# A change to a kernel

A Trainium2 kernel in raw Bass for eight cores. Each change is traced through the code before it is run; then its result is given, and at the end why.

## The inputs

From the reference program:

~~~python
kernel_name = 'mk_sandwich_d1_jaxref_2048_308333'
def setup_inputs(seed: int = 0):
    np.random.seed(seed)
    _w = jnp.asarray
    def _L0_attn_setup():
        import jax, jax.numpy as jnp
        import numpy as np
        B, S, DM = (2, 2048, 2048)
        H, KVH, HD = (16, 4, 128)
        REP = H // KVH
        ROPE_BASE = 10000.0
        EPS = 1e-06
        def _rope_tables(seq_len, dim):
            inv_freq = 1.0 / ROPE_BASE ** (jnp.arange(0, dim, 2, dtype=jnp.float32) / dim)
            t = jnp.arange(seq_len, dtype=jnp.float32)
            freqs = jnp.outer(t, inv_freq)
            emb = jnp.concatenate([freqs, freqs], -1)
            return (jnp.cos(emb), jnp.sin(emb))
        def _rotate_half(x):
            d = x.shape[-1] // 2
            return jnp.concatenate([-x[..., d:], x[..., :d]], axis=-1)
        key = jax.random.key(seed)
        k0, k1, k2, k3, k4 = jax.random.split(key, 5)
        w = lambda k, o, i: jax.random.normal(k, (o, i), jnp.float32) * (1.0 / np.sqrt(i))
        return {'x': jax.random.normal(k0, (B, S, DM), jnp.float32), 'Wq': w(k1, H * HD, DM), 'Wk': w(k2, KVH * HD, DM), 'Wv': w(k3, KVH * HD, DM), 'Wo': w(k4, DM, H * HD)}
    _L0_attn_in = _L0_attn_setup()
    def _L0_ffn_setup():
        import jax, jax.numpy as jnp
        import numpy as np
        EPS = 1e-08
        def _quantize(w):
            gamma = jnp.mean(jnp.abs(w))
            return jnp.clip(jnp.round(w / (gamma + EPS)), -1.0, 1.0)
        def _bitlinear(x, w):
            return jnp.matmul(x, _quantize(w).T)
        key = jax.random.key(seed)
        k1, k2, k3, k4 = jax.random.split(key, 4)
        d, h = (2048, 5632)
        x = jax.random.normal(k1, (4, 2048, d), dtype=jnp.float32)
        w1 = jax.random.normal(k2, (h, d), dtype=jnp.float32)
        w2 = jax.random.normal(k3, (h, d), dtype=jnp.float32)
        w3 = jax.random.normal(k4, (d, h), dtype=jnp.float32)
        return {'x': x, 'w1': w1, 'w2': w2, 'w3': w3}
    _L0_ffn_in = _L0_ffn_setup()
    _d = {
        "L0_attn_x": _L0_attn_in["x"],
        "L0_attn_Wq": _L0_attn_in["Wq"],
        "L0_attn_Wk": _L0_attn_in["Wk"],
        "L0_attn_Wv": _L0_attn_in["Wv"],
        "L0_attn_Wo": _L0_attn_in["Wo"],
        "L0_ffn_w1": _L0_ffn_in["w1"],
        "L0_ffn_w2": _L0_ffn_in["w2"],
        "L0_ffn_w3": _L0_ffn_in["w3"],
    }
    _x0 = _d["L0_attn_x"]
    _d["L0_attn_x"] = jax.random.normal(jax.random.fold_in(jax.random.key(seed), 1), (8, 2048, 2048), dtype=_x0.dtype)
    del _x0
    return _d
~~~

## The kernel

This version passes the check below. Parts that the changes do not touch are left out, as marked.

~~~python
import numpy as np
import ml_dtypes
from contextlib import ExitStack
import concourse.bass as bass
import concourse.mybir as mybir
from concourse.bass_utils import run_bass_kernel_spmd
from concourse.alu_op_type import AluOpType as OP
F32 = mybir.dt.float32
BF16 = mybir.dt.bfloat16
FP8 = mybir.dt.float8e4
AF = mybir.ActivationFunctionType
AXL = mybir.AxisListType
BF = ml_dtypes.bfloat16
S, D, HD = 2048, 2048, 128
NT = 16
HFF = 5632
NHC = HFF // 128
NW = HFF * D
# ... lines 19 to 26 stand in the diff
KF = 131072
VT = 147456
RING = 163840
WB = 180224
CS = 188416
# ... lines 32 to 41 stand in the diff
OD = 40960
class Pieces:
    def __init__(self):
        self.rows = []
        self.at = {}
# ... lines 47 to 53 stand in the diff
            self.at.setdefault(place, []).append(n)
            tot[eng] += 1
            self.cnt.append(dict(tot))
            if kind != "gam":
                self.cast[(kind, idx)] = tot[eng]
        def gamma(place, engs):
            for e in engs:
                k = next(gam, None)
                if k is not None:
                    put(place, e, "gam", k)
# ... lines 64 to 69 left out
        for r in range(NU):
# ... lines 71 to 73 left out
            elif 29 <= r < 33:
                strip = 4 + r - 29
            elif 45 <= r < 49:
                strip = 8 + r - 45
            elif 56 <= r < 60:
                strip = 12 + r - 56
            if strip is not None:
                put(("u", r), "A", "wq", 2 * strip)
                put(("u", r), "A", "wq", 2 * strip + 1)
            elif r >= 68:
# ... lines 84 to 95 stand in the diff
PC = Pieces()
NPC = len(PC.rows)
NRA, NRD = PC.cnt[-1]["A"], PC.cnt[-1]["D"]
def q_unit(r):
    if r < 16:
        return r % 4, r // 4
# ... lines 102 to 140 stand in the diff
            self.prev.append(last[sl])
            last[sl] = n
        self.n = {row: n for n, row in enumerate(self.rows)}
        self.signs, c = {}, 0
        for row in self.rows:
            if row[0] in "qw":
                c += 1
                self.signs[row] = c
SC = Strips()
def build_nc():
    nc = bass.Bass("TRN2", target_bir_lowering=False)
    def ext(name, shape, dt=F32):
        return nc.dram_tensor(name, shape, dt, kind="ExternalInput").ap()
# ... lines 154 to 157 left out
    w1s = ext("w1s", [NHC, 128, 2048])
    w2s = ext("w2s", [NHC, 128, 2048])
    w3s = ext("w3s", [NHC, 128, 2048])
    cosd = ext("cosd", [128, S], BF16)
    sind = ext("sind", [128, S], BF16)
# ... lines 163 to 168 stand in the diff
        psa = ctx.enter_context(nc.psum_tensor("psa", [128, 2048], F32))
        psb = ctx.enter_context(nc.psum_tensor("psb", [128, 2048], F32))
        arena = big[:]
        def sem(name):
            return ctx.enter_context(nc.semaphore(name))
        def f32(off, cols):
            return arena[:, off // 4:off // 4 + cols]
        def b16(off, cols):
            return arena[:, off // 4:off // 4 + cols // 2].bitcast(BF16)
        def f8(off, cols):
            return arena[:, off // 4:off // 4 + cols // 4].bitcast(FP8)
        def bank(k, c0=0, n=512):
            t = psa if k < 4 else psb
            return t[:, 512 * (k % 4) + c0:512 * (k % 4) + c0 + n]
        def bank16(k):
            return bank(k).bitcast(BF16)
        def after(eng, s, n):
            if n > 0:
                eng.wait_ge(s, n)
        q_all = b16(Q0, 16 * S).rearrange("p (h t) -> p h t", t=S)
# ... lines 189 to 198 left out
        qb = [b16(TMP + 3072 + 1024 * n, 512) for n in range(2)]
# ... lines 200 to 206 left out
        gcol = f32(FIX + 1024, 220)
        onesf = f32(FIX + 1904, 128)
# ... lines 209 to 216 left out
        gsum = col[:, 16:19]
        thr = col[:, 20:26]
# ... lines 219 to 229 stand in the diff
                b16(HID1, NHC * 256).rearrange("p (h t) -> p h t", t=256)]
        x1d = [f32(X1D + 8192 * n, 2048) for n in range(2)]
        od = [f32(OD + 8192 * n, 2048) for n in range(2)]
        def strip(g, h):
            if g == 3:
                return b16([WB, WB + 4096, KF, KF + 4096][h], 2048)
            return b16(49152 + 4096 * h, 2048)
        def unit_strip(r):
            return strip(None if r < 16 else (r - 16) // 16, r % 4)
        def qchunk(g, i):
            return q_all[:, 4 * g:4 * g + 4, 128 * i:128 * i + 128]
# ... lines 241 to 246 left out
        r_act, r_dve = sem("ring_act"), sem("ring_dve")
        setup = sem("setup")
        a_bn, a_stat, a_ln, a_rstd = sem("a_bn"), sem("a_stat"), sem("a_ln"), sem("a_rstd")
        a_xn, a_tr, a_xnt = sem("a_xn"), sem("a_tr"), sem("a_xnt")
        a_pv, a_v = sem("a_pv"), sem("a_v")
        a_p, a_qb, a_cs, a_rot = sem("a_p"), sem("a_qb"), sem("a_cs"), sem("a_rot")
        a_exp, a_min, a_fin = sem("a_exp"), sem("a_min"), sem("a_fin")
        t_s, t_m, t_nd, t_ln, t_x = sem("t_s"), sem("t_m"), sem("t_nd"), sem("t_ln"), sem("t_x")
        t_o, t_sc, t_st = sem("t_o"), sem("t_sc"), sem("t_st")
        t_kt, t_ke = sem("t_kt"), sem("t_ke")
        xr_ld = [sem(f"xr_ld{n}") for n in range(2)]
        x1_st = [sem(f"x1_st{n}") for n in range(2)]
        b_u, b_cp, b_bn, b_st1, b_ln1 = sem("b_u"), sem("b_cp"), sem("b_bn"), sem("b_st1"), sem("b_ln1")
        b_r1, b_nm, b_xb, b_x1 = sem("b_r1"), sem("b_nm"), sem("b_xb"), sem("b_x1")
# ... lines 261 to 269 stand in the diff
        x1_ld = [sem(f"x1_ld{n}") for n in range(2)]
# ... lines 271 to 280 stand in the diff
            return 4 if t == NT - 1 else 1
        ND = [sum(parts(t) for t in range(k)) for k in range(NT + 1)]
        block = ctx.enter_context(nc.Block())
        @block.sync
        def _(sp):
            def load_piece(n):
                _, kind, k = PC.rows[n]
                if kind == "wv":
                    src = wv[k]
                elif kind == "wk":
                    src = wqk[k // 2, k % 2]
                elif kind == "wq":
                    src = wqk[4 + k // 2, k % 2]
                elif kind == "wo":
                    src = wo[k // 2, k % 2]
                else:
                    w = w1s if k < 88 else w2s
                    src = w[(k % 88) // 2, :, 1024 * (k % 2):1024 * (k % 2) + 1024]
# ... lines 299 to 307 left out
            sp.dma_start(out=cst_t, in_=cst).then_inc(c_ld, 16)
            load_pieces(("x", 0))
            sp.wait_ge(a_xn, 9)
            sp.dma_start(out=cos_t, in_=cosd).then_inc(cs_ld, 16)
            sp.dma_start(out=sin_t, in_=sind).then_inc(cs_ld, 16)
            for i in range(1, NT):
# ... lines 314 to 316 left out
            for n in range(4):
                load_pieces(("t", n))
# ... lines 319 to 327 stand in the diff
                if p is None:
# ... lines 329 to 351 stand in the diff
                sp.dma_start(out=x1d[t % 2], in_=x1s[128 * t:128 * t + 128, :]).then_inc(x1_ld[t % 2], 16)
# ... lines 353 to 359 stand in the diff
            load_x1(0)
            sp.dma_start(out=hbuf[1], in_=hids[1]).then_inc(h_ld[1], 16)
            load_x1(1)
            for t in range(2, NT):
                if t % 2 == 0 and t + 2 < NT:
                    sp.wait_ge(d_u, 4 * t)
                    sp.dma_start(out=hbuf[(t // 2 + 1) % 2], in_=hids[t // 2 + 1]).then_inc(
                        h_ld[(t // 2 + 1) % 2], 16)
                load_x1(t)
            sp.wait_ge(y_st[0], 16 * 8)
            sp.wait_ge(y_st[1], 16 * (7 + 4))
        @block.gpsimd
        def _(pool):
            for i in range(NT):
                if 1 <= i < 4:
                    pool.wait_ge(r_act, (2, 4, 6)[i - 1])
                after(pool, a_xn, i - 3)
# ... lines 377 to 380 left out
            for i in range(NT):
                pool.wait_ge(b_x1, i + 1)
                pool.dma_start(out=x1s[128 * i:128 * i + 128, :], in_=ob[i % 2]).then_inc(x1_st[i % 2], 16)
# ... lines 384 to 393 stand in the diff
                    pool.wait_ge(d_y, ND[t] + k + 1)
                    pool.dma_start(out=y[128 * t:128 * t + 128, n * k:n * k + n],
                                   in_=od[t % 2][:, n * k:n * k + n]).then_inc(y_st[t % 2], 16)
        @block.tensor
        def _(pe):
            def transposes(src, banks, s, first_wait):
                for half in range(2):
                    first_wait(half)
                    for k in range(8):
                        d = 8 * half + k
                        mm = pe.transpose(bank16(banks[half])[:, 128 * k:128 * k + 128],
# ... lines 405 to 510 left out
            for n in range(7):
# ... lines 512 to 527 left out
                for oc in oc_at[n]:
                    pe.wait_ge(r_act, PC.cast[("wo", 2 * oc + 1)])
                    for b in ([0, 3], [0, 1, 3])[n] if n < 2 else range(4):
                        mm = wo_mm(0, oc, b, b)
# ... lines 532 to 541 left out
            for i in range(1, NT):
# ... lines 543 to 545 left out
                for b in range(4):
                    u = 4 * i + b
                    after(pe, b_cp, u - 5)
                    for oc in range(16):
                        mm = wo_mm(i, oc, b, u)
                    mm.then_inc(b_u, 1)
# ... lines 552 to 610 stand in the diff
                                mm.then_inc(d_u, 1)
                    continue
# ... lines 613 to 615 left out
                if t == 1:
                    pe.wait_ge(c_hid, 4 * NHC)
                for b in range(4):
                    after(pe, d_cp, 4 * (t - 2) + b + 1)
                    for hc in range(NHC):
                        mm = ffn2_mm(t, b, hc)
                    mm.then_inc(d_u, 1)
        @block.scalar
        def _(act):
            def use_pieces(place, lo=0, hi=9):
                for n in PC.of(place, "A")[lo:hi]:
                    _, kind, k = PC.rows[n]
                    act.wait_ge(r_ld[n % 4], 16 * (n // 4 + 1))
                    src = ring[n % 4]
# ... lines 630 to 632 left out
                    if kind == "wv":
                        dst = wvb[:, 1024 * k:1024 * k + 1024]
                    elif kind == "wk":
                        dst = strip(None, k // 2)[:, 1024 * (k % 2):1024 * (k % 2) + 1024]
# ... lines 637 to 722 left out
            def evict2(i):
                for half in range(2):
                    act.wait_ge(b_tr, 2 * i + half + 1)
                    act.copy(q_all[:, 8 * half:8 * half + 8, 128 * i:128 * i + 128],
                             hv(bank16(((5, 6) if i < 15 else (3, 7))[half]))).then_inc(b_xnt, 1)
            def signs(row):
                kind, k = row
                n = SC.n[row]
                c = SC.signs[row]
# ... lines 732 to 751 stand in the diff
                act.activation(sb, src, AF.Sign, bias=thr[:, 2 * w + 1:2 * w + 2]).then_inc(c_sgn, 1)
            for b in range(4):
                copy_o(0, b)
            use_pieces(("b", 0))
            for i in range(1, NT + 1):
# ... lines 757 to 760 left out
                if i < NT:
                    copy_o(i, 0)
                    copy_o(i, 1)
                rstd_x1(i - 1)
                if i < NT:
# ... lines 766 to 807 stand in the diff
                act.activation(lnv[0], mv[0][:, 1:2], AF.Ln, bias=eps_ln4).then_inc(d_ln, 1)
                act.wait_ge(d_ln, t + 1)
# ... lines 810 to 827 left out
        def _(dve):
# ... lines 829 to 930 left out
            def threshold(w, bk, n):
                dve.wait_ge(g_mm, n)
                dve.tensor_scalar(thr[:, 2 * w:2 * w + 1], bank(bk, 0, 1), 0.5 / NW, 0.5 * EPS_Q,
                                  OP.mult, OP.add)
                dve.tensor_scalar(thr[:, 2 * w + 1:2 * w + 2], bank(bk, 0, 1), -0.5 / NW, -0.5 * EPS_Q,
                                  OP.mult, OP.add).then_inc(g_thr, 1)
            def norm2(i):
                dve.wait_ge(b_r2, i + 1)
                if i >= 2:
                    dve.wait_ge(b_tr, 2 * (i - 1))
                else:
                    dve.wait_ge(a_p, NU)
                dve.tensor_scalar(xnb[i % 2], ob[i % 2], mv2[:, 0:1], rstd2,
                                  OP.subtract, OP.mult).then_inc(b_xn, 1)
            for b in range(3):
# ... lines 946 to 952 stand in the diff
                neg_mean(i - 1)
                x1_tile(i - 1)
# ... lines 955 to 1018 stand in the diff
            def finish(t):
# ... lines 1020 to 1022 left out
                dve.tensor_scalar(nmr, mv[0][:, 0:1], rstd[0], -1.0, OP.mult, OP.mult).then_inc(d_nm, 1)
                n = D // parts(t)
                for k in range(parts(t)):
                    dve.wait_ge(d_xb, ND[t] + k + 1)
                    dve.scalar_tensor_tensor(od[t % 2][:, n * k:n * k + n], od[t % 2][:, n * k:n * k + n],
                                             rstd[0], x1d[t % 2][:, n * k:n * k + n],
                                             OP.mult, OP.add).then_inc(d_y, 1)
# ... lines 1030 to 1073 left out
~~~

## The check

Each version is built for the chip and then run in the instruction-level simulator with its race detector on. The run must end, and the outputs must be finite and agree with the reference within bounds. A version can fail by a data race, a semaphore race, a deadlock, NaN or inf, wrong values, a read of memory that it has not written, or a refusal by the build. The simulator fills memory that was never written with NaN and refuses most reads of bytes that still belong to an earlier tile.

## Change 1, to the kernel above

~~~diff
--- before.py
+++ after.py
@@ -19,8 +19,7 @@
 EPS_LN, EPS_ATT, EPS_Q = 1e-5, 1e-6, 1e-8
 NU = 80
 LAG = 22
-NA = 11
-NW2A = 28
+NPAIR = 44
 ARENA_F32 = 52984
 Q0 = 0
 XN = 65536
@@ -32,10 +31,17 @@
 TMP = 196608
 FIX = 208896
 W3Q = 65536
-HIDO = 155648
-QS = 188416
-SB = 200704
-SIG = 204800
+TX = 65536
+GATE = 114688
+PU = KF + 6144
+WS1 = KF
+QS1 = VT
+HIDO = VT + 8192
+QS0 = 188416
+WS0 = 196608
+EARLY = 196608
+W3T = 202752
+SB = 204800
 HID0 = 163840
 HID1 = 0
 X1D = 24576
@@ -47,7 +53,7 @@
         self.cnt = []
         self.cast = {}
         tot = {"A": 0, "D": 0}
-        gam = iter(range(88 + 2 * NW2A))
+        gam = iter(range(176))
         def put(place, eng, kind, idx):
             n = len(self.rows)
             self.rows.append((eng, kind, idx))
@@ -84,12 +90,12 @@
                 put(("u", r), "A", "wo", 2 * (r - 68))
                 put(("u", r), "A", "wo", 2 * (r - 68) + 1)
             else:
-                gamma(("u", r), "AD")
+                gamma(("u", r), "ADA" if r >= 33 and r % 2 else "AD")
         for n in range(4):
             put(("t", n), "A", "wo", 24 + 2 * n)
             put(("t", n), "A", "wo", 25 + 2 * n)
         for i in range(NT):
-            gamma(("b", i), "ADAD" if i < 2 else "ADA")
+            gamma(("b", i), "ADAD")
         assert next(gam, None) is None
     def of(self, place, eng):
         return [n for n in self.at.get(place, []) if self.rows[n][0] == eng]
@@ -102,39 +108,49 @@
     return 4 + 4 * ((r - 16) // 16) + r % 4, (r // 4) % 4
 def upd_count(j):
     return 15 * (j // 16) + min(j % 16 + 1, 15)
-SEQ = ([2 * h for h in range(NA)] + [2 * h + 1 for h in range(NA)] + list(range(2 * NA, 2 * NHC)))
-POS = {s: p for p, s in enumerate(SEQ)}
-UNITS = [(0, 0), (0, 1), (0, 2), (2, 0), (2, 1), (2, 2), (0, 3), (2, 3)]
-for _s in SEQ[2:]:
-    UNITS += [(_s, _t) for _t in range(4)]
-UIDX = {u: n for n, u in enumerate(UNITS)}
-GATES = [(s // 2, t) for s, t in UNITS if s % 2 == 0]
-GIDX = {g: n for n, g in enumerate(GATES)}
-def unit_bank(s, tb):
-    return 4 * ((s // 2 if s // 2 < NA else s) % 2) + tb
-PREV_USER = {}
-_last = {}
-for _u in UNITS:
-    PREV_USER[_u] = _last.get(unit_bank(*_u))
-    _last[unit_bank(*_u)] = _u
-NG2 = NHC - NW2A
-G2_AT = {p: [NW2A + 2 * p, NW2A + 2 * p + 1] for p in range(NG2 // 2)}
-G3_AT = {p: [k for k in range(3 * (p - 8) // 2, 3 * (p - 7) // 2) if k < NHC] for p in range(8, 40)}
-P_G2, P_G3 = 9, 40
-Q3_AT = {p: [p - 42] for p in range(42, 42 + NHC)}
+PLAIN = [(0, 0), (0, 1), (0, 2), (1, 0), (1, 1), (1, 2), (0, 3), (1, 3)]
+ORDER = [(1, 0), (6, 0), (5, 0), (1, 1), (6, 1), (5, 1), (7, 0), (2, 0), (4, 0), (7, 1), (3, 0),
+         (2, 1), (4, 1), (3, 1)]
+OUTS = [(1, 2), (0, 0), (1, 0), (1, 3), (0, 2), (0, 1), (1, 1), (0, 3)]
+BANKS = {1: 0, 2: 0, 6: 1, 7: 1, 5: 2, 3: 2, 4: 3}
+NCU = 8 + 14 * (NPAIR - 1)
+def strip_of(p):
+    return (p // 2) % 2, 2 * (p // 4) + p % 2
+def done_u(m, prod, j):
+    return 8 + 14 * (m - 1) + ORDER.index((prod, j)) + 1
+def end_u(m):
+    return 8 + 14 * m
+def nth(m, j):
+    return 2 * (m - 1) + j + 1
+def hid_n(m, k, tb):
+    return 8 * ((m - 1) // 2) + OUTS.index((k, tb)) + 1
+def sig_n(m, k, tb):
+    return 8 * (m // 2 - 1) + OUTS.index((k, tb)) + 1
+G3_AT, Q3_AT = {}, {}
+_k = 0
+for _m in range(1, 19):
+    G3_AT[_m] = list(range(_k, min(_k + (2 if _m % 2 else 3), NHC)))
+    _k += len(G3_AT[_m])
+P_G3 = 19
+for _m in range(20, 42):
+    Q3_AT[_m] = [2 * (_m - 20), 2 * (_m - 20) + 1]
+G3_NTH, _c = {}, {0: 0, 1: 0}
+for _m in G3_AT:
+    for _k in G3_AT[_m]:
+        _c[_m % 2] += 1
+        G3_NTH[_k] = (_m % 2, _c[_m % 2])
 class Strips:
     def __init__(self):
-        self.rows = [("q", 0), ("q", 1), ("q", 2), ("q", 3)]
-        for p in range(2 * NHC):
-            self.rows += [("h", k) for k in G2_AT.get(p, [])]
-            self.rows += [("g", k) for k in G3_AT.get(p, [])]
-            self.rows += [("w", k) for k in Q3_AT.get(p + 1, [])]
-            if p + 4 < 2 * NHC:
-                self.rows.append(("q", p + 4))
+        self.rows = [("q", p) for p in range(4)]
+        for m in range(1, NPAIR):
+            if m + 1 < NPAIR:
+                self.rows += [("q", 2 * m + 2), ("q", 2 * m + 3)]
+            self.rows += [("g", k) for k in G3_AT.get(m, [])]
+            self.rows += [("w", k) for k in Q3_AT.get(m, [])]
         self.slot, self.use, self.prev = [], [], []
-        seen, last = [0, 0, 0], [None, None, None]
+        seen, last = [0] * 4, [None] * 4
         for n in range(len(self.rows)):
-            sl = n % 2 if n < 4 else (n - 2) % 3
+            sl = 3 if n < 2 else (n - 2) % 3
             seen[sl] += 1
             self.slot.append(sl)
             self.use.append(seen[sl])
@@ -163,6 +179,7 @@
     cst = ext("cst", [128, 512], BF16)
     y = nc.dram_tensor("y", [S, D], F32, kind="ExternalOutput").ap()
     x1s = nc.dram_tensor("x1s", [S, D], F32, kind="Internal").ap()
+    w3f = nc.dram_tensor("w3f", [NHC, 128, 2048], FP8, kind="Internal").ap()
     hids = nc.dram_tensor("hids", [8, 128, NHC, 256], BF16, kind="Internal").ap()
     with ExitStack() as ctx:
         big = ctx.enter_context(nc.sbuf_tensor("arena", [128, ARENA_F32], F32))
@@ -219,11 +236,17 @@
         wo_t = b16(XN, 16 * 2048).rearrange("p (c o) -> p c o", o=2048)
         ob = [f32(KF + 8192 * n, 2048) for n in range(2)]
         xr = [f32(VT + 8192 * n, 2048) for n in range(2)]
-        cring = [f32(RING + 8192 * n, 2048) for n in range(3)]
-        qst = [b16(QS + 4096 * n, 2048) for n in range(3)]
+        cring = [f32(RING + 8192 * n, 2048) for n in range(3)] + [f32(EARLY, 2048)]
+        qop = [[b16(q + 4096 * k, 2048) for k in range(2)] for q in (QS0, QS1)]
+        wsum = [[b16(w + 2048 * k, 1024) for k in range(3)] for w in (WS0, WS1)]
         sb = b16(SB, 2048)
-        sig = [f32(SIG + 2048 * n, 512) for n in range(2)]
-        gate = [f32(W3Q + 8192 * n, 2048) for n in range(NA)]
+        w3t = f8(W3T, 2048)
+        tx = {k: b16(TX + 16384 * n, 8192).rearrange("p (d t) -> p d t", t=1024)
+              for n, k in enumerate((1, 2, 4))}
+        gate = [[f32(GATE + 2048 * (4 * k + tb), 512) for tb in range(4)] for k in range(2)]
+        p1 = [f32(PU + 2048 * j, 512) for j in range(2)]
+        u2 = [f32(PU + 4096 + 2048 * j, 512) for j in range(2)]
+        u3 = f32(PU + 8192, 512)
         hout = [b16(HIDO + 4096 * n, 2048) for n in range(2)]
         w3q = f8(W3Q, NHC * 2048).rearrange("p (h o) -> p h o", o=2048)
         hbuf = [b16(HID0, NHC * 256).rearrange("p (h t) -> p h t", t=256),
@@ -261,9 +284,16 @@
         b_bn2, b_st2, b_ln2, b_r2 = sem("b_bn2"), sem("b_st2"), sem("b_ln2"), sem("b_r2")
         b_xn, b_tr, b_xnt = sem("b_xn"), sem("b_tr"), sem("b_xnt")
         g_sum, g_mm, g_thr = sem("g_sum"), sem("g_mm"), sem("g_thr")
-        s_ld = [sem(f"strip_ld{n}") for n in range(3)]
-        c_sgn, c_q, c_g2, c_g3 = sem("c_sgn"), sem("c_q"), sem("c_g2"), sem("c_g3")
-        c_u, c_sig, c_hid = sem("c_u"), sem("c_sig"), sem("c_hid")
+        s_ld = [sem(f"strip_ld{n}") for n in range(4)]
+        c_sgn, c_q = sem("c_sgn"), sem("c_q")
+        c_g3 = [sem("c_g3_dve"), sem("c_g3_act")]
+        c_u, c_sig0, c_sig, c_hid = sem("c_u"), sem("c_sig0"), sem("c_sig"), sem("c_hid")
+        s_t = sem("s_t")
+        s_p1, s_u2, s_u3 = sem("s_p1"), sem("s_u2"), sem("s_u3")
+        s_c22, s_c21, s_c12 = sem("s_c22"), sem("s_c21"), sem("s_c12")
+        w_s1, w_s2, c_w = sem("w_s1"), sem("w_s2"), sem("c_w")
+        w_st = sem("w3_st")
+        w_ld = [sem(f"w3_ld{n}") for n in range(6)]
         h_st = [sem(f"hid_st{n}") for n in range(2)]
         h_ld = [sem(f"hid_ld{n}") for n in range(2)]
         h_first = sem("hid_first")
@@ -271,10 +301,6 @@
         d_u, d_cp, d_bn, d_st, d_ln = sem("d_u"), sem("d_cp"), sem("d_bn"), sem("d_st"), sem("d_ln")
         d_r, d_nm, d_xb, d_y = sem("d_r"), sem("d_nm"), sem("d_xb"), sem("d_y")
         y_st = [sem(f"y_st{n}") for n in range(2)]
-        def gate_tile(hc, tb):
-            if hc < NA:
-                return gate[hc][:, 512 * tb:512 * tb + 512]
-            return sig[(4 * hc + tb) % 2]
         BR = [0, 1, 2, 7, 3, 4]
         PB = [1, 2, 0]
         def parts(t):
@@ -319,9 +345,8 @@
             def load_strip(n):
                 kind, k = SC.rows[n]
                 if kind == "q":
-                    src = (w1s if SEQ[k] % 2 == 0 else w2s)[SEQ[k] // 2]
-                elif kind == "h":
-                    src = w2s[k]
+                    w, hc = strip_of(k)
+                    src = (w1s, w2s)[w][hc]
                 else:
                     src = w3s[k]
                 p = SC.prev[n]
@@ -329,23 +354,29 @@
                     if SC.slot[n] < 2:
                         sp.wait_ge(r_act, NRA)
                         sp.wait_ge(r_dve, NRD)
+                    elif SC.slot[n] == 2:
+                        sp.wait_ge(b_tr, 32)
                     else:
-                        sp.wait_ge(b_tr, 32)
-                elif SC.rows[p][0] == "h":
-                    sp.wait_ge(c_g2, SC.rows[p][1] - NW2A + 1)
+                        sp.wait_ge(b_u, 8)
+                        sp.wait_ge(b_cp, 8)
                 elif SC.rows[p][0] == "g":
-                    sp.wait_ge(c_g3, SC.rows[p][1] + 1)
+                    who, c = G3_NTH[SC.rows[p][1]]
+                    sp.wait_ge(c_g3[who], c)
                 else:
                     sp.wait_ge(c_sgn, SC.signs[SC.rows[p]])
                 sl = SC.slot[n]
                 sp.dma_start(out=cring[sl], in_=src).then_inc(s_ld[sl], 16)
             for i in range(NT):
+                if i == 9:
+                    load_strip(0)
+                if i == 14:
+                    load_strip(1)
                 load_pieces(("b", i))
-            for n in range(len(SC.rows)):
+            for n in range(2, len(SC.rows)):
                 load_strip(n)
             def load_x1(t):
                 if t < 2:
-                    sp.wait_ge(c_u, len(UNITS))
+                    sp.wait_ge(c_u, NCU)
                     sp.wait_ge(x1_st[t], 128)
                 else:
                     sp.wait_ge(d_y, ND[t - 1])
@@ -353,7 +384,21 @@
             sp.wait_ge(h_st[0], 16 * 20)
             sp.wait_ge(h_st[1], 16 * 20)
             sp.wait_ge(c_sgn, 2 * NHC + NHC)
+            sp.wait_ge(c_g3[0], 44 - 18)
+            sp.wait_ge(c_g3[1], 18)
             sp.dma_start(out=hbuf[0][:, 0:40], in_=hids[0, :, 0:40]).then_inc(h_first, 16)
+            def load_w3(n, lo, hi):
+                sp.dma_start(out=w3q[:, lo:hi], in_=w3f[lo:hi].rearrange("h p o -> p h o")).then_inc(w_ld[n], 16)
+            sp.wait_ge(w_st, 16 * NHC)
+            sp.wait_ge(c_u, done_u(NPAIR - 1, 5, 1))
+            load_w3(0, 0, 8)
+            load_w3(1, 8, 16)
+            sp.wait_ge(c_u, done_u(NPAIR - 1, 4, 1))
+            load_w3(2, 16, 24)
+            sp.wait_ge(c_u, NCU)
+            sp.wait_ge(c_hid, 4 * NHC)
+            for n in range(3, 6):
+                load_w3(n, 8 * n, min(8 * n + 8, NHC))
             sp.wait_ge(h_st[0], 16 * 22)
             sp.wait_ge(h_st[1], 16 * 22)
             sp.dma_start(out=hbuf[0][:, 40:44], in_=hids[0, :, 40:44]).then_inc(h_ld[0], 16)
@@ -384,10 +429,22 @@
                 if i + 2 < NT:
                     pool.dma_start(out=xr[i % 2], in_=x0[128 * (i + 2):128 * (i + 3), :]).then_inc(
                         xr_ld[i % 2], 16)
-            for hc in range(NHC):
-                pool.wait_ge(c_hid, 4 * hc + 4)
+            def store_hid(m, k):
+                hc = 2 * (m // 2) + k
+                pool.wait_ge(c_hid, max(hid_n(m, k, tb) for tb in range(4)))
                 pool.dma_start(out=hids[:, :, hc, :].rearrange("a p t -> p a t"),
-                               in_=hout[hc % 2].rearrange("p (a t) -> p a t", t=256)).then_inc(h_st[hc % 2], 16)
+                               in_=hout[k].rearrange("p (a t) -> p a t", t=256)).then_inc(h_st[k], 16)
+            def store_w3(k):
+                pool.wait_ge(c_q, SC.signs[("w", k)])
+                pool.dma_start(out=w3f[k], in_=w3t).then_inc(w_st, 16)
+            for m in range(1, NPAIR + 1):
+                if m >= 2 and (m - 1) % 2 == 1:
+                    store_hid(m - 1, 1)
+                    store_hid(m - 1, 0)
+                for k in Q3_AT.get(m - 1, [])[1:]:
+                    store_w3(k)
+                for k in Q3_AT.get(m, [])[:1]:
+                    store_w3(k)
             for t in range(NT):
                 n = D // parts(t)
                 for k in range(parts(t)):
@@ -552,59 +609,94 @@
                 if i == 1:
                     pe.wait_ge(t_x, 64)
                     pe.wait_ge(t_st, 60)
-                if i == 13:
-                    pe.wait_ge(b_xnt, 24)
+                if i == 10:
+                    pe.wait_ge(b_xnt, 18)
                     pe.wait_ge(g_sum, 1)
                     pe.matmul(bank(5, 0, 1), onesf, gsum[:, 0:1], start=True, stop=True).then_inc(g_mm, 1)
                     pe.wait_ge(g_thr, 1)
                 t2(i - 1, (5, 6))
-            for s, tb in UNITS:
-                p = POS[s]
-                if (s, tb) == (2, 1):
+            def sum_mm(bk, w):
+                pe.wait_ge(g_sum, w + 1)
+                pe.matmul(bank(bk, 0, 1), onesf, gsum[:, w:w + 1], start=True, stop=True).then_inc(g_mm, 1)
+            for k, tb in PLAIN:
+                if (k, tb) == (0, 0):
+                    pe.wait_ge(b_xnt, 24)
+                if (k, tb) == (0, 1):
+                    pe.wait_ge(b_xnt, 30)
+                    sum_mm(5, 1)
+                if (k, tb) == (1, 1):
                     t2(15, (3, 7))
-                if (s, tb) == (0, 0):
-                    pe.wait_ge(b_xnt, 24)
-                if (s, tb) == (2, 1):
-                    pe.wait_ge(b_xnt, 30)
-                if (s, tb) == (0, 3):
+                    pe.wait_ge(g_thr, 2)
+                if (k, tb) == (0, 3):
                     pe.wait_ge(b_xnt, 32)
-                if s == 0 and tb < 3:
+                if k == 0 and tb < 3:
                     pe.wait_ge(b_cp, 61 + tb)
                 if tb == 0:
-                    pe.wait_ge(c_q, SC.signs[("q", p)])
-                prev = PREV_USER[(s, tb)]
-                if prev is not None:
-                    if prev[0] % 2 == 0:
-                        pe.wait_ge(c_sig, GIDX[(prev[0] // 2, tb)] + 1)
-                    else:
-                        pe.wait_ge(c_hid, 4 * (prev[0] // 2) + tb + 1)
-                if p == P_G2 and tb == 2:
-                    pe.wait_ge(c_sig, GIDX[(p - 1, 0)] + 1)
-                    pe.wait_ge(g_sum, 2)
-                    pe.matmul(bank(0, 0, 1), onesf, gsum[:, 1:2], start=True, stop=True).then_inc(g_mm, 1)
-                if p == P_G2 + 1 and tb == 0:
-                    pe.wait_ge(g_thr, 2)
-                if p == P_G3 and tb == 2:
-                    pe.wait_ge(c_hid, 4 * (p // 2 - 1) + 1)
-                    pe.wait_ge(g_sum, 3)
-                    pe.matmul(bank(4, 0, 1), onesf, gsum[:, 2:3], start=True, stop=True).then_inc(g_mm, 1)
-                if p == P_G3 + 1 and tb == 0:
-                    pe.wait_ge(g_thr, 3)
+                    pe.wait_ge(c_q, k + 1)
                 for d in range(16):
-                    mm = pe.matmul(bank(unit_bank(s, tb)), qst[p % 3][:, 128 * d:128 * d + 128],
+                    mm = pe.matmul(bank(4 * k + tb), qop[0][k][:, 128 * d:128 * d + 128],
                                    q_all[:, d, 512 * tb:512 * tb + 512], start=(d == 0), stop=(d == 15))
                 mm.then_inc(c_u, 1)
+            def weights(m, prod):
+                qa, qb = qop[m % 2]
+                s1, s2, s4 = wsum[m % 2]
+                return {1: qa[:, 0:1024], 2: qa[:, 1024:2048], 3: s4, 4: qb[:, 1024:2048], 5: s1, 6: s2,
+                        7: qb[:, 0:1024]}[prod]
+            def tokens(prod, j, d):
+                if prod in (4, 5, 6):
+                    return tx[{5: 1, 6: 2, 4: 4}[prod]][:, d, 512 * j:512 * j + 512]
+                c = 512 * j + (1024 if prod in (3, 7) else 0)
+                return q_all[:, d + (8 if prod in (2, 3) else 0), c:c + 512]
+            def bank_free(m, prod, j):
+                first = {1: (j, 0), 6: (j, 1), 5: (j, 2), 4: (j, 3)}
+                if prod == 2:
+                    pe.wait_ge(s_p1, nth(m, j))
+                elif prod == 7:
+                    pe.wait_ge(s_u2, nth(m, j))
+                elif prod == 3:
+                    pe.wait_ge(s_c22, nth(m, j))
+                elif m == 1:
+                    pe.wait_ge(c_sig0, PLAIN.index(first[prod]) + 1)
+                elif prod == 1 and m % 2 == 0:
+                    pe.wait_ge(c_hid, hid_n(m - 1, 0, j))
+                elif prod == 1:
+                    pe.wait_ge(c_sig, sig_n(m - 1, 0, j))
+                elif prod == 6:
+                    pe.wait_ge(s_u3, nth(m - 1, j))
+                elif prod == 5:
+                    pe.wait_ge(s_c12, nth(m - 1, j))
+                else:
+                    pe.wait_ge(s_c21, nth(m - 1, j))
+            t_need = {(5, 0): 1, (6, 0): 2, (4, 0): 3, (5, 1): 4, (6, 1): 5, (4, 1): 6, (7, 0): 7, (7, 1): 8}
+            for m in range(1, NPAIR):
+                pe.wait_ge(c_w, 2 * m)
+                if m == P_G3:
+                    pe.wait_ge(s_c21, nth(m - 1, 0))
+                    sum_mm(3, 2)
+                    pe.wait_ge(g_thr, 3)
+                for prod, j in ORDER:
+                    bank_free(m, prod, j)
+                    if m == 1 and (prod, j) in t_need:
+                        pe.wait_ge(s_t, t_need[(prod, j)])
+                    w = weights(m, prod)
+                    for d in range(8):
+                        mm = pe.matmul(bank(4 * j + BANKS[prod]), w[:, 128 * d:128 * d + 128], tokens(prod, j, d),
+                                       start=(d == 0 and prod in (1, 4, 5, 6)),
+                                       stop=(d == 7 and prod in (2, 3, 4, 7)), skip_group_check=True)
+                    mm.then_inc(c_u, 1)
             def ffn2_mm(t, b, hc):
                 return pe.matmul(bank(4 * (t % 2) + b), hbuf[(t // 2) % 2][:, hc, 128 * (t % 2):128 * (t % 2) + 128],
                                  w3q[:, hc, 512 * b:512 * b + 512], start=(hc == 0), stop=(hc == NHC - 1))
             for t in range(NT):
                 if t == 0:
-                    pe.wait_ge(c_sig, 4 * NHC)
-                    pe.wait_ge(c_q, 3 * NHC)
+                    pe.wait_ge(c_hid, hid_n(NPAIR - 1, 0, 2))
+                    pe.wait_ge(s_c21, nth(NPAIR - 1, 0))
                     pe.wait_ge(h_first, 16)
                     for hc in range(NHC):
                         if hc == 40:
                             pe.wait_ge(h_ld[0], 16)
+                        if hc % 8 == 0:
+                            pe.wait_ge(w_ld[hc // 8], 16)
                         for b in range(4):
                             mm = ffn2_mm(0, b, hc)
                             if hc == NHC - 1:
@@ -732,20 +824,21 @@
                 act.wait_ge(s_ld[SC.slot[n]], 16 * SC.use[n])
                 src = cring[SC.slot[n]]
                 if kind == "q":
-                    w = SEQ[k] % 2
-                    if k == 0:
-                        act.wait_ge(g_thr, 1)
-                    if k == NA:
-                        act.wait_ge(g_thr, 2)
-                    if k >= 3:
-                        act.wait_ge(c_u, max(UIDX[(SEQ[k - 3], t)] for t in range(4)) + 1)
-                    dst = qst[k % 3]
+                    m = k // 2
+                    w = m % 2
+                    if k % 2 == 0 and m < 2:
+                        act.wait_ge(g_thr, m + 1)
+                    if m == 1:
+                        act.wait_ge(b_x1, 15)
+                    elif m >= 2:
+                        act.wait_ge(c_u, end_u(m - 2))
+                    dst = qop[m % 2][k % 2]
                 else:
                     w = 2
                     if k == 0:
                         act.wait_ge(g_thr, 3)
-                        act.wait_ge(c_hid, 4 * NA)
-                    dst = w3q[:, k]
+                    after(act, w_st, 16 * k)
+                    dst = w3t
                 act.activation(dst, src, AF.Sign, bias=thr[:, 2 * w:2 * w + 1],
                                saturate=False if kind == "w" else None)
                 after(act, c_q, c - 1)
@@ -766,42 +859,77 @@
                     copy_o(i, 2)
                     copy_o(i, 3)
                     use_pieces(("b", i))
-                if i >= 14:
-                    signs(("q", i - 14))
-            def sigmoid(hc, tb):
-                n = 4 * hc + tb
-                act.wait_ge(c_u, UIDX[(2 * hc, tb)] + 1)
-                if hc >= NA:
-                    act.wait_ge(c_hid, n - 1)
-                if (hc, tb) in ((8, 0), (9, 0)):
-                    act.wait_ge(x1_st[hc - 8], 128)
-                act.activation(gate_tile(hc, tb), bank(unit_bank(2 * hc, tb)), AF.Sigmoid).then_inc(c_sig, 1)
-            for tb in range(3):
-                sigmoid(0, tb)
+                if i in (12, 15):
+                    signs(("q", i // 15))
+            def sigmoid0(k, tb):
+                act.wait_ge(c_u, PLAIN.index((k, tb)) + 1)
+                act.activation(gate[k][tb], bank(4 * k + tb), AF.Sigmoid).then_inc(c_sig0, 1)
+            def keep_p1(m, j):
+                act.wait_ge(c_u, done_u(m, 1, j))
+                if m == 1:
+                    act.wait_ge(x1_st[1], 128)
+                    act.wait_ge(x1_st[0], 128)
+                    act.wait_ge(b_xn, 16)
+                elif m % 2 == 0:
+                    act.wait_ge(c_hid, hid_n(m - 1, 1, 2 + j))
+                else:
+                    act.wait_ge(s_u3, nth(m - 1, j))
+                act.copy(p1[j], bank(4 * j)).then_inc(s_p1, 1)
+            def sigmoid(m, k, tb):
+                if m % 2:
+                    return
+                j = tb % 2
+                if (k, tb // 2) == (0, 0):
+                    act.wait_ge(c_u, done_u(m, 2, j))
+                    act.wait_ge(c_hid, hid_n(m - 1, k, tb))
+                    src = bank(4 * j)
+                else:
+                    made = {(1, 1): s_c22, (1, 0): s_c21, (0, 1): s_c12}[(k, tb // 2)]
+                    act.wait_ge(made, nth(m, j))
+                    src = gate[k][tb]
+                act.activation(gate[k][tb], src, AF.Sigmoid).then_inc(c_sig, 1)
+            def abs_sum(k):
+                n = SC.n[("g", k)]
+                act.wait_ge(s_ld[SC.slot[n]], 16 * SC.use[n])
+                src = cring[SC.slot[n]]
+                act.activation(src, src, AF.Abs, accum_out=gcol[:, 176 + k:177 + k]).then_inc(c_g3[1], 1)
+            sigmoid0(0, 0)
+            sigmoid0(0, 1)
+            signs(("q", 2))
+            sigmoid0(0, 2)
+            sigmoid0(1, 0)
             evict2(15)
-            for hc, tb in GATES[3:8]:
-                sigmoid(hc, tb)
-            for p in range(1, 2 * NHC):
-                hc = SEQ[p] // 2
-                if p >= 2 and SEQ[p] % 2 == 0:
-                    sigmoid(hc, 0)
-                    sigmoid(hc, 1)
-                elif p > 2 * NA:
-                    sigmoid(hc, 2)
-                    sigmoid(hc, 3)
-                if p + 2 < 2 * NHC:
-                    signs(("q", p + 2))
-                if 2 <= p < NA:
-                    sigmoid(hc, 2)
-                    sigmoid(hc, 3)
-                for k in Q3_AT.get(p, []):
-                    signs(("w", k))
+            signs(("q", 3))
+            for k, tb in PLAIN[4:]:
+                sigmoid0(k, tb)
+            for m in range(1, NPAIR):
+                w3 = Q3_AT.get(m, [])
+                keep_p1(m, 0)
+                if m >= 2:
+                    sigmoid(m - 1, 0, 3)
+                if m + 1 < NPAIR:
+                    signs(("q", 2 * m + 2))
+                keep_p1(m, 1)
+                if m + 1 < NPAIR:
+                    signs(("q", 2 * m + 3))
+                if w3:
+                    signs(("w", w3[0]))
+                sigmoid(m, 1, 2)
+                sigmoid(m, 0, 0)
+                sigmoid(m, 1, 0)
+                if w3:
+                    signs(("w", w3[1]))
+                for k, tb in OUTS[3:7]:
+                    sigmoid(m, k, tb)
+                if m % 2 == 1:
+                    for k in G3_AT.get(m, []):
+                        abs_sum(k)
             def copy_d(t, b):
                 act.wait_ge(d_u, 4 * t + b + 1)
                 if b == 0:
                     after(act, y_st[t % 2], 16 * (t // 2))
                     if t < 2:
-                        act.wait_ge(c_u, len(UNITS))
+                        act.wait_ge(c_u, NCU)
                 act.copy(od[t % 2][:, 512 * b:512 * b + 512], bank(4 * (t % 2) + b)).then_inc(d_cp, 1)
             def rstd_d(t):
                 act.wait_ge(d_st, t + 1)
@@ -946,7 +1074,7 @@
                 stat_o(0, b)
             use_pieces(("b", 0))
             for i in range(1, NT + 1):
-                if i == 14:
+                if i == 11:
                     threshold(0, 5, 1)
                 stat_o(i - 1, 3)
                 aggr_o(i - 1)
@@ -955,64 +1083,154 @@
                 if i < NT:
                     stat_o(i, 0)
                     stat_o(i, 1)
+                if i == NT:
+                    threshold(1, 5, 2)
                 norm2(i - 1)
                 if i < NT:
                     stat_o(i, 2)
                     use_pieces(("b", i))
-                if i == 12:
+                if i == 15:
+                    dve.wait_ge(r_act, NRA)
+                    dve.wait_ge(r_dve, NRD)
+                    dve.reduce_sum(gsum[:, 1:2], gcol[:, 88:176], axis=AXL.X).then_inc(g_sum, 1)
+                if i == 9:
                     last = max(n for n in range(NPC) if PC.rows[n][1:] == ("gam", 87))
                     dve.wait_ge(r_act, PC.cnt[last]["A"])
                     dve.wait_ge(r_dve, PC.cnt[last]["D"])
                     dve.reduce_sum(gsum[:, 0:1], gcol[:, 0:88], axis=AXL.X).then_inc(g_sum, 1)
-                if i >= 14:
-                    s = i - 14
-                    dve.wait_ge(c_sgn, SC.signs[("q", s)])
-                    dve.tensor_tensor(qst[s % 3], qst[s % 3], sb, OP.add).then_inc(c_q, 1)
+                if i in (12, 15):
+                    s = i // 15
+                    dve.wait_ge(c_sgn, s + 1)
+                    dve.tensor_tensor(qop[0][s], qop[0][s], sb, OP.add).then_inc(c_q, 1)
             def add_signs(row):
                 dve.wait_ge(c_sgn, SC.signs[row])
-                dst = qst[row[1] % 3] if row[0] == "q" else w3q[:, row[1]]
+                kind, k = row
+                dst = qop[(k // 2) % 2][k % 2] if kind == "q" else w3t
                 dve.tensor_tensor(dst, dst, sb, OP.add,
-                                  saturate=None if row[0] == "q" else False).then_inc(c_q, 1)
-            def hidden(hc, tb):
-                dve.wait_ge(c_u, UIDX[(2 * hc + 1, tb)] + 1)
-                dve.wait_ge(c_sig, GIDX[(hc, tb)] + 1)
-                if tb == 0:
-                    after(dve, h_st[hc % 2], 16 * (hc // 2))
-                dve.tensor_tensor(hout[hc % 2][:, 512 * tb:512 * tb + 512], bank(unit_bank(2 * hc + 1, tb)),
-                                  gate_tile(hc, tb), OP.mult).then_inc(c_hid, 1)
-            def abs_sum(row, c, done):
-                n = SC.n[row]
-                dve.wait_ge(s_ld[SC.slot[n]], 16 * SC.use[n])
-                dve.reduce_sum(gcol[:, c:c + 1], cring[SC.slot[n]], axis=AXL.X,
-                               apply_absolute_value=True).then_inc(done, 1)
-            for p in range(2 * NHC):
-                hc, value = SEQ[p] // 2, SEQ[p] % 2 == 1
-                if value:
-                    hidden(hc, 0)
-                    hidden(hc, 1)
-                if p == P_G2:
-                    threshold(1, 0, 2)
-                if p >= 1 and p + 2 < 2 * NHC:
-                    add_signs(("q", p + 2))
-                if value:
-                    hidden(hc, 2)
-                    hidden(hc, 3)
-                for k in G2_AT.get(p, []):
-                    abs_sum(("h", k), 88 + 2 * NW2A + k - NW2A, c_g2)
-                for k in G3_AT.get(p, []):
-                    abs_sum(("g", k), 176 + k, c_g3)
-                if p == P_G2 - 1:
-                    dve.wait_ge(r_act, NRA)
-                    dve.wait_ge(r_dve, NRD)
-                    dve.wait_ge(c_g2, NG2)
-                    dve.reduce_sum(gsum[:, 1:2], gcol[:, 88:176], axis=AXL.X).then_inc(g_sum, 1)
-                if p == P_G3 - 1:
-                    dve.wait_ge(c_g3, NHC)
+                                  saturate=None if kind == "q" else False).then_inc(c_q, 1)
+            def s12(m):
+                qa, qb = qop[m % 2]
+                s1, s2, _ = wsum[m % 2]
+                dve.wait_ge(c_q, SC.signs[("q", 2 * m + 1)])
+                dve.tensor_tensor(s1, qb[:, 0:1024], qb[:, 1024:2048], OP.add).then_inc(w_s1, 1)
+                dve.wait_ge(w_s1, m)
+                dve.tensor_tensor(s2, s1, qa[:, 0:1024], OP.subtract).then_inc(w_s2, 1)
+            def s34(m):
+                qa, qb = qop[m % 2]
+                _, s2, s4 = wsum[m % 2]
+                dve.tensor_tensor(qb[:, 0:1024], qa[:, 0:1024], qb[:, 0:1024], OP.subtract).then_inc(c_w, 1)
+                dve.wait_ge(w_s2, m)
+                dve.tensor_tensor(s4, qa[:, 1024:2048], s2, OP.subtract).then_inc(c_w, 1)
+            def t124(j):
+                def quarter(k, n):
+                    return q_all[:, 8 * k:8 * k + 8, 1024 * n + 512 * j:1024 * n + 512 * j + 512]
+                def block(k):
+                    return tx[k][:, :, 512 * j:512 * j + 512]
+                if j == 0:
+                    dve.wait_ge(b_u, 64)
+                dve.wait_ge(b_xnt, 24 + 8 * j)
+                dve.tensor_tensor(block(1), quarter(0, 1), quarter(0, 0), OP.subtract).then_inc(s_t, 1)
+                dve.wait_ge(s_t, 3 * j + 1)
+                dve.tensor_tensor(block(2), quarter(1, 1), block(1), OP.subtract).then_inc(s_t, 1)
+                dve.wait_ge(s_t, 3 * j + 2)
+                dve.tensor_tensor(block(4), block(2), quarter(1, 0), OP.subtract).then_inc(s_t, 1)
+            def t3(j):
+                dve.wait_ge(c_u, (6, 8)[j])
+                c = 1024 + 512 * j
+                dve.tensor_tensor(q_all[:, 0:8, c:c + 512], q_all[:, 8:16, c:c + 512], q_all[:, 0:8, c:c + 512],
+                                  OP.subtract).then_inc(s_t, 1)
+            def sum_u2(m, j):
+                dve.wait_ge(c_u, done_u(m, 6, j))
+                dve.wait_ge(s_p1, nth(m, j))
+                dve.tensor_tensor(u2[j], bank(4 * j + 1), p1[j], OP.add).then_inc(s_u2, 1)
+            def sum_u3(m, j):
+                dve.wait_ge(c_u, done_u(m, 7, j))
+                dve.tensor_tensor(u3, bank(4 * j + 1), p1[j], OP.add).then_inc(s_u3, 1)
+            def out22(m, j):
+                dve.wait_ge(s_u3, nth(m, j))
+                dst = p1[j] if m % 2 else gate[1][2 + j]
+                dve.tensor_tensor(dst, bank(4 * j + 2), u3, OP.add).then_inc(s_c22, 1)
+            def out21(m, j):
+                dve.wait_ge(c_u, done_u(m, 4, j))
+                dst = u3 if m % 2 else gate[1][j]
+                dve.tensor_tensor(dst, u3, bank(4 * j + 3), OP.subtract).then_inc(s_c21, 1)
+            def out12(m, j):
+                dve.wait_ge(c_u, done_u(m, 3, j))
+                dst = u2[j] if m % 2 else gate[0][2 + j]
+                dve.tensor_tensor(dst, bank(4 * j + 2), u2[j], OP.add).then_inc(s_c12, 1)
+            def hidden(m, k, tb):
+                if m % 2 == 0:
+                    return
+                j = tb % 2
+                if (k, tb // 2) == (0, 0):
+                    dve.wait_ge(c_u, done_u(m, 2, j))
+                    src = bank(4 * j)
+                else:
+                    made, src = {(1, 1): (s_c22, p1[j]), (1, 0): (s_c21, u3), (0, 1): (s_c12, u2[j])}[(k, tb // 2)]
+                    dve.wait_ge(made, nth(m, j))
+                if m == 1:
+                    dve.wait_ge(c_sig0, 8)
+                else:
+                    dve.wait_ge(c_sig, sig_n(m - 1, k, tb))
+                    dve.wait_ge(h_st[k], 16 * (m // 2))
+                dve.tensor_tensor(hout[k][:, 512 * tb:512 * tb + 512], src, gate[k][tb], OP.mult).then_inc(c_hid, 1)
+            def abs_sum(m, n0, n1):
+                if m % 2:
+                    return
+                for k in G3_AT.get(m, [])[n0:n1]:
+                    n = SC.n[("g", k)]
+                    dve.wait_ge(s_ld[SC.slot[n]], 16 * SC.use[n])
+                    dve.reduce_sum(gcol[:, 176 + k:177 + k], cring[SC.slot[n]], axis=AXL.X,
+                                   apply_absolute_value=True).then_inc(c_g3[0], 1)
+            t124(0)
+            add_signs(("q", 2))
+            add_signs(("q", 3))
+            s12(1)
+            s34(1)
+            t124(1)
+            t3(0)
+            t3(1)
+            for m in range(1, NPAIR + 1):
+                if m >= 2:
+                    out12(m - 1, 1)
+                    hidden(m - 1, 0, 3)
+                if m == NPAIR:
+                    break
+                sum_u2(m, 0)
+                for k in Q3_AT.get(m - 1, [])[1:]:
+                    add_signs(("w", k))
+                if m + 1 < NPAIR:
+                    add_signs(("q", 2 * m + 2))
+                sum_u2(m, 1)
+                if m + 1 < NPAIR:
+                    add_signs(("q", 2 * m + 3))
+                    s12(m + 1)
+                sum_u3(m, 0)
+                out22(m, 0)
+                if m + 1 < NPAIR:
+                    s34(m + 1)
+                hidden(m, 1, 2)
+                hidden(m, 0, 0)
+                out21(m, 0)
+                abs_sum(m, 0, 1)
+                hidden(m, 1, 0)
+                sum_u3(m, 1)
+                out22(m, 1)
+                for k in Q3_AT.get(m, [])[:1]:
+                    add_signs(("w", k))
+                hidden(m, 1, 3)
+                out12(m, 0)
+                hidden(m, 0, 2)
+                hidden(m, 0, 1)
+                out21(m, 1)
+                hidden(m, 1, 1)
+                abs_sum(m, 1, 3)
+                if m == P_G3 - 1:
+                    dve.wait_ge(c_g3[0], 26)
+                    dve.wait_ge(c_g3[1], 18)
                     dve.reduce_sum(gsum[:, 2:3], gcol[:, 176:220], axis=AXL.X).then_inc(g_sum, 1)
-                if p == P_G3:
-                    threshold(2, 4, 3)
-                for k in Q3_AT.get(p, []):
-                    add_signs(("w", k))
+                if m == P_G3 - 1:
+                    threshold(2, 3, 3)
             def stat_d(t, b):
                 dve.wait_ge(d_cp, 4 * t + b + 1)
                 bn(od[t % 2], stats[0], b, d_bn)
~~~

### Trace

**1. Hunks in order.**
- Constants: the unit tables go; TX, GATE, PU, WS0/WS1, QS0/QS1, EARLY, W3T and SB are placed.
- Pieces: 176 `gam` pieces, with more per place.
- Schedule: PLAIN, ORDER, OUTS, BANKS and counters. Strips gets four slots, slot 3 for rows 0 and 1.
- DRAM `w3f`; new arena views `qop`, `wsum`, `tx`, `gate`, `p1`, `u2`, `u3`, `w3t`.
- Semaphores: `s_*`, `w_*`, `c_w`, `c_sig0`, two `c_g3`.
- SP: early strip loads, reload of w3 from `w3f`. Pool: `store_hid`, `store_w3`.
- PE: eight plain units, then 14 half-depth products per pair. ACT and DVE follow. Thresholds move to i=11 and i=16.

**2. Space.** In bytes:
- TX 65536 to 114688; gate to 131072.
- WS1 131072 to 137216; p1 to 141312; u2 to 145408; u3 to 147456.
- QS1 to 155648; hout to 163840; cring 0..2 to 188416.
- QS0 to 196608; WS0 to 202752; w3t to 204800; sb to 208896, which is FIX.

EARLY (196608 to 204800) overlaps WS0 and w3t. Its last reader is `signs(("q", 1))`, and DVE waits for `c_sgn` 2 before `s12(2)`. Nothing live overlaps among the new names.

**3. Is the algebra right?** Weights are A11, A12 = halves of qa and A21, A22 = halves of qb. `s12` and `s34` give S1=A21+A22, S2=S1-A11, S3=A11-A21, S4=A12-S2. `t124` gives T1=B12-B11, T2=B22-T1, T4=T2-B21; `t3` gives B22-B12. Bank 0 collects P1+P2, bank 1 P6 then P7, bank 2 P5 then P3, bank 3 P4. `out22` is U3+P5, `out21` is U3-P4, `out12` is P1+P6+P5+P3. These are the Winograd forms, so the values are right. Each group starts with a full-bank `start`, and P2, P7 and P3 continue their own bank only.

**4. Do the gamma and threshold moves deadlock?** PE at i=10 waits for `b_xnt` 18 (tiles 0..8) and `g_sum` 1 from DVE i=9. DVE reaches `threshold(0, 5, 1)` at i=11, after iteration 10, whose `norm2(9)` waits for `b_r2` 10 and `b_tr` 16. For w2, `gsum[:, 1:2]` is made at DVE i=15. PE does `sum_mm(5, 1)` before (0,1) and waits for `g_thr` 2 only at (1,1), after issuing `t2(15)`; DVE runs threshold, then `norm2(15)`. The cycle does not form, provided `evict2(14)` comes early in ACT's last trip, which is a left-out line.

**5. Strip and sign order.** Row order per m is q(2m+2), q(2m+3), g rows, w rows. ACT does q, q, w0, w1; DVE does q, q, w0, then w1 at the start of the next m. Both keep row order, so `SC.signs` matches. First trip: q2 is sign 3, q3 is sign 4. Totals are 88+44=132, as SP waits. G3 gives 9·2 odd and 8·3+2=26 even; 18+26=44 agrees with the waits.

**6. Could w3t be overwritten during its store?** `after(act, w_st, 16 * k)` precedes the write, and the store of k waits for its `c_q`. One store is in flight at a time, so the semaphore count is unambiguous. For m=41, w1 is added at m=42 and stored in Pool's m=42 trip.

**7. Product loop, m=1, m=2, m=43.** At m=1 banks are freed by `c_sig0`. At m=2, P1 waits for `hid_n(1, 0, j)`, P6 for `s_u3` and P5 for `s_c12`. `keep_p1` at m=2 waits until `hidden(1, 1, 2+j)` has read p1. `out12` has no direct wait for u2, but PE waited for `s_u2` before P7 and P3 follows it, so `done_u(m, 3, j)` carries the order. At m=43, the FFN's banks 0..3 are covered by `hid_n(43, 0, 2)` and `s_c21`. `c_hid` ends at 22·8=176.

**8. w3q reload.** Loads 0..2 overwrite tx[1], tx[2], tx[4] after P5 and P4 of m=43 with j=1; P6 comes before P5. The rest wait for NCU and `c_hid` 176. Each chunk has its own `w_ld`. Closed.

**9. Who last used the bytes of the new buffers at entry from phase B?**
- QS1 is xr[0]: ACT waits for `b_x1` 15, so tile 14's residual has been read.
- hout is xr[1]: DVE itself read tile 15 there.
- gate and tx lie in wo_t: `b_u` 64, or a later PE unit.
- p1, u2 and u3 lie in ob: `keep_p1(1, 0)` waits for `x1_st[1]` 128, `x1_st[0]` 128 and `b_xn` 16, and `sum_u2` follows `s_p1`.
- WS1 is KF to KF+6144, the first 6144 bytes of ob[0]. What holds its first write?

**10. The first write to WS1.** DVE runs, before the m loop:
`t124(0)`, `add_signs(("q", 2))`, `add_signs(("q", 3))`, `s12(1)`, `s34(1)`.
`s12(1)` picks `wsum[1]`, so s1 covers 131072..133120, s2 up to 135168, and s4 in `s34(1)` up to 137216. Its wait is `dve.wait_ge(c_q, SC.signs[("q", 2 * m + 1)])`, that is 4, then `w_s1`.

The other user is Pool: `pool.wait_ge(b_x1, i + 1)`, then a DMA out of `ob[i % 2]` with `x1_st[i % 2]` +16. For i=14 this reads ob[0], and its end is `x1_st[0]` = 128 (eighth even tile).

**11. Does anything carry `x1_st[0]` 128 to DVE before `s12(1)`?**
- `t124(0)` waits for `b_u` 64 and `b_xnt` 24: PE and ACT events.
- `add_signs` waits for `c_sgn` 3 and 4. ACT before that waits for `g_thr` 2, `b_x1` 15, `s_ld`, `c_u` and `b_tr`. `b_x1` 15 only permits the store to begin.
- SP's strip loads wait for `r_act`, `r_dve`, `b_tr`, `b_u`, `b_cp`, `c_sgn` or `c_g3`; `x1_st` appears only in `load_x1`, far later.
- ACT's wait for 128 is in `keep_p1(1, 0)`, which ACT issues after `signs(("q", 3))`, and DVE's `s12(1)` needs only the latter.
- Reuse of ob[0] by tile 14 itself could have required at most 112; no tile 16 exists to require 128. The `copy_o` and `x1_tile` bodies are left out, but neither has a reason to wait for the eighth store before it is made.

The removed sigmoid carried `act.wait_ge(x1_st[hc - 8], 128)` for exactly these bytes; the new code places the wait only in front of p1. So DVE's write of s1, s2 and s4 is unordered with the DMA's read of tile 14. The Trainium skill's DMA page says the completion semaphore is the ordering a kernel author has, and that only its full count means completion.

**12. Remaining places.** `t3(0)` waits for `c_u` 6 and `t3(1)` for 8, the last plain readers of those tokens. `store_hid` is guarded by `h_st[k]` before hout is rewritten. `sum_mm(3, 2)` at m=19 waits for `s_c21` of m=18, and DVE's threshold follows its own `g_sum`. No further fault was found.

**13. Weighing.** The arithmetic, counts and progress hold. One fault stands: `s12(1)` and `s34(1)` overwrite ob[0] with no order after the x1 store of tile 14. The lack of order exists on any schedule, even if the store usually finishes earlier, so the race detector is expected to report it. The forecast is a data race; residual doubt is a wait in left-out lines.

Verdict before the run: it fails with a data race (chance of passing: 13 in 100).

### Result

The version failed with a data race.

~~~text
RaceCondition: Single-core race (core 0)
WRITE(arena) without proper synchronization with prior op READ(arena) that updates x1_st0 to 128, but this WRITE only waited on x1_st0 >= 112. The prior op is SDMA packets on SWDGE queue 0 (qPoolDynamic) engines 0,1,2,3,4,5,6,7,8,9,10,11,12,13,14,15 (#46 on engine 0).
Prior Instruction I-1061 :  PL DMACopy out=[dt.float32@x1s_set+3670016:[[2048, 128], [1, 2048]]] in=[dt.float32@arena_set+32768:[[52984, 128], [1, 2048]]] queue=qPoolDynamic mode=Copy oob_is_err=True cce_op=AluOpType.bypass single_packet=False ant_dge_precooked=False  update:S[x1_st0]+=16
Current Instruction I-19676 : DVE TensorTensor out=[dt.bfloat16@arena_set+65536:[[105968, 128], [1, 1024]]] in=[dt.bfloat16@arena_set+75776:[[105968, 128], [1, 1024]], dt.bfloat16@arena_set+76800:[[105968, 128], [1, 1024]]] op=AluOpType.add  update:S[w_s1]++1
~~~

## Trying a fix

Steps 10 and 11 found this fault. I-1061 is Pool's store of tile 14 from ob[0], ending at x1_st0 = 128; I-19676 is `s12(1)` writing s1 with w_s1, covered only to 112. Step 9's other buffers are ordered, so one DVE wait before `s12(1)` suffices.

~~~diff
--- before.py
+++ after.py
@@ -1186,4 +1186,5 @@
             add_signs(("q", 2))
             add_signs(("q", 3))
+            dve.wait_ge(x1_st[0], 128)
             s12(1)
             s34(1)
~~~

The wait orders all eight stores from ob[0] before s1, s2 and, in DVE's program order, s4 in `s34(1)`. Store 14 needs only `b_x1` 15, which DVE raised earlier, so no cycle forms. No count or space changes. ACT already covers p1 with both store semaphores, and u2 and u3 follow it. A second fault that this race hid, or one in left-out lines, remains the main risk. Chance of passing: 83 in 100.

The patched version failed with a data race.

~~~text
RaceCondition: Single-core race (core 0)
WRITE(arena) without proper synchronization with prior op READ(arena) which is DVE instruction #950, but this WRITE is only synchronized with DVE instructions through #949.
Prior Instruction I-19724 : DVE TensorTensor out=[dt.bfloat16@arena_set+79872:[[105968, 128], [1, 512]]] in=[dt.float32@arena_set+36352:[[52984, 128], [1, 512]], dt.float32@arena_set+30720:[[52984, 128], [1, 512]]] op=AluOpType.mult  update:S[c_hid]++1
Current Instruction I-19726 : DVE TensorTensor out=[dt.float32@arena_set+36352:[[52984, 128], [1, 512]]] in=[dt.float32@psb_set+512:[[2048, 128], [1, 512]], dt.float32@arena_set+34816:[[52984, 128], [1, 512]]] op=AluOpType.add  update:S[s_u3]++1
~~~

### A second try, on top of the first

The first race is gone; a second shows. I-19724 is `hidden(1, 1, 0)`, reading u3 at word 36352, byte 145408. I-19726 is `sum_u3(1, 1)`, rewriting u3. The former's own wait on `s_c21` covers DVE only through out21, #949; the latter waits only for product 7, which PE may issue without `c_hid`. Change 1 shares one u3 between both j, so program order alone carries this hazard. The rewrite must wait for hid_n(m, 1, 0) when m is odd. When m is even, the last reader is `out21(m, 0)`, so `s_c21` is needed. The same slip stands at u2[1]: for even m, `sum_u2(m, 1)` follows `hidden(m - 1, 0, 3)`, whose read neither `s_p1` nor product 6 covers. That write needs hid_n(m - 1, 0, 3). Other u2 rewrites are covered by later DVE or ACT waits.

~~~diff
--- before.py
+++ after.py
@@ -1141,8 +1141,14 @@
                                   OP.subtract).then_inc(s_t, 1)
             def sum_u2(m, j):
+                if j == 1 and m % 2 == 0:
+                    dve.wait_ge(c_hid, hid_n(m - 1, 0, 3))
                 dve.wait_ge(c_u, done_u(m, 6, j))
                 dve.wait_ge(s_p1, nth(m, j))
                 dve.tensor_tensor(u2[j], bank(4 * j + 1), p1[j], OP.add).then_inc(s_u2, 1)
             def sum_u3(m, j):
+                if j == 1 and m % 2:
+                    dve.wait_ge(c_hid, hid_n(m, 1, 0))
+                elif j == 1:
+                    dve.wait_ge(s_c21, nth(m, 0))
                 dve.wait_ge(c_u, done_u(m, 7, j))
                 dve.tensor_tensor(u3, bank(4 * j + 1), p1[j], OP.add).then_inc(s_u3, 1)
~~~

Each added wait names an increment of an earlier DVE instruction, so it cannot form a cycle, and OUTS matches DVE's issue order, so the counts are exact. They cover the last reads of u3 for both parities and of u2[1] for even m. Rewrites of p1, gate and wsum appear ordered by existing waits. The space plan is unchanged. A further race, or a numerical bound not yet reached, is the remaining risk. Chance of passing: 77 in 100.

The patched version passed the check.

The pass confirms that the added waits together close every race the check found; the patched version was not run on a chip. They order both reported pairs and keep the change's layout and instruction order. The first wait holds DVE until Pool's store of tile 14 has landed; the others hold DVE for its own earlier instructions, and for these the runs do not show whether a chip would meet a fault or only the check is quieted. The message showed only the odd-m u3 case: the even-m wait on `s_c21` and the `sum_u2` wait rest on the code and were not tested alone. The second try says that `s_p1` does not cover the read of u2[1] for even m; that is too wide. From m=22 on it does, because before `keep_p1(m, 1)` ACT's `signs(("q", 2 * m + 2))` waits for the `c_q` of a w3 row that DVE adds after `hidden(m - 1, 0, 3)`.

## Why change 1 failed

The rule that decides the first fault: a new writer on a compute engine must be ordered after the full completion of a DMA that reads its bytes, and `b_x1` only lets that store start. The run shows it, and the Trainium skill's DMA page agrees. Before the change, ACT's `act.wait_ge(x1_st[hc - 8], 128)` stood in front of the first gate tiles laid over ob. A chip would be exposed too: if the store were late, x1 rows of tile 14 would hold weight sums. Whether that happens is not run.

The rule for the second fault: the check does not take DVE program order as order between a read and a later DVE write of the same bytes. The writer needs an explicit drain before it or a wait that reaches the reader, either on the reader's own or a later DVE count, or on another engine's event that waited for one. Both j share u3, and its rewrite had no such wait. Before the change there was no u3. No chip result is shown for this read-then-write case.

The trace in hindsight. The forecast was right, and by the reported cause: steps 10 and 11 named `s12(1)`, tile 14 and the count 128. Step 11 rested partly on left-out `copy_o` and `x1_tile`; the message's 112 settles that.

Step 8 holds: in ORDER (6, 1) does precede (5, 1), so the wait for P5 with j=1 also covers the load over tx[2].

Step 13's "One fault stands" was too few. The first try's run got past `s12(1)` and stopped at `sum_u3(1, 1)`. Step 7 did follow the data into `out12`, and PE's wait for `s_u2` bears that out, but it never asked what orders the rewrite of u3, or of u2[1] in the next pair, after its last DVE reader. Step 12's "No further fault was found" ended the search before that question. The patched version's pass gives no sign of a third fault.

To carry over. When a new buffer is laid over one that a DMA store reads, check that its first writer, if it is a compute engine, is ordered, by its own wait or through another engine's, after that store's full completion, and not merely after the event that lets the store start. When one scratch tile is reused on one engine, check also that each rewrite comes behind an explicit drain or a wait that reaches its last reader.
